# A change to a kernel

A Trainium2 kernel in raw Bass. Each change is traced through the code before it is run; then its result is given, and at the end why.

## The inputs

From the reference program:

~~~python
kernel_name = 'mk_decoder_postln_d2_seqx_r8_8f6f4b'
~~~

The reference program's inputs, by name, type and shape:

~~~text
x: float32 [4, 256, 128]
ctx_512: float32 [4, 256, 64]
L0_attn_W_qkv: float32 [384, 128]
L0_attn_W_out: float32 [128, 128]
L0_xattn_ln1_g: float32 [128]
L0_xattn_ln1_b: float32 [128]
L0_xattn_ln2_g: float32 [128]
L0_xattn_ln2_b: float32 [128]
L0_xattn_a1_wq: float32 [16, 128, 32]
L0_xattn_a1_wk: float32 [16, 128, 32]
L0_xattn_a1_wv: float32 [16, 128, 32]
L0_xattn_a1_li1_w: float32 [512, 128]
L0_xattn_a1_li1_b: float32 [128]
L0_xattn_a1_lnx_g: float32 [128]
L0_xattn_a1_lnx_b: float32 [128]
L0_xattn_a1_lny_g: float32 [128]
L0_xattn_a1_lny_b: float32 [128]
L0_xattn_a1_ln3_g: float32 [128]
L0_xattn_a1_ln3_b: float32 [128]
L0_xattn_a1_li2_w: float32 [128, 512]
L0_xattn_a1_li2_b: float32 [512]
L0_xattn_a1_li3_w: float32 [512, 128]
L0_xattn_a1_li3_b: float32 [128]
L0_xattn_a2_wq: float32 [16, 128, 32]
L0_xattn_a2_wk: float32 [16, 64, 32]
L0_xattn_a2_wv: float32 [16, 64, 32]
L0_xattn_a2_li1_w: float32 [512, 128]
L0_xattn_a2_li1_b: float32 [128]
L0_xattn_a2_lnx_g: float32 [128]
L0_xattn_a2_lnx_b: float32 [128]
L0_xattn_a2_lny_g: float32 [64]
L0_xattn_a2_lny_b: float32 [64]
L0_xattn_a2_ln3_g: float32 [128]
L0_xattn_a2_ln3_b: float32 [128]
L0_xattn_a2_li2_w: float32 [128, 512]
L0_xattn_a2_li2_b: float32 [512]
L0_xattn_a2_li3_w: float32 [512, 128]
L0_xattn_a2_li3_b: float32 [128]
L0_ffn_router_w: float32 [128, 16]
L0_ffn_router_b: float32 [16]
L0_ffn_w1: float32 [16, 128, 256]
L0_ffn_b1: float32 [16, 256]
L0_ffn_w2: float32 [16, 256, 128]
L0_ffn_b2: float32 [16, 128]
L1_attn_W_K: float32 [16, 64, 128]
L1_attn_W_Q: float32 [16, 64, 128]
L1_attn_W_V: float32 [16, 64, 128]
L1_attn_W_O: float32 [128, 1024]
L1_xattn_Wq: float32 [128, 128]
L1_xattn_bq: float32 [128]
L1_xattn_Wk: float32 [64, 128]
L1_xattn_bk: float32 [128]
L1_xattn_Wv: float32 [64, 128]
L1_xattn_bv: float32 [128]
L1_xattn_Wo: float32 [128, 128]
L1_xattn_bo: float32 [128]
L1_ffn_Wr: float32 [128, 8]
L1_ffn_W1: float32 [8, 128, 512]
L1_ffn_b1: float32 [8, 512]
L1_ffn_W2: float32 [8, 512, 128]
L1_ffn_b2: float32 [8, 128]
~~~

## The kernel

This version passes the check below. Parts that the changes do not touch are left out, as marked.

~~~python
import concourse.bass as bass
from concourse import mybir
from contextlib import ExitStack
import numpy as np
fp32 = mybir.dt.float32
bf16 = mybir.dt.bfloat16
f32r = mybir.dt.float32r
u32 = mybir.dt.uint32
ALU = mybir.AluOpType
ACT = mybir.ActivationFunctionType
AX = mybir.AxisListType
P = 128
NB, T, C, CC = 4, 256, 128, 64
TT = T // P
HEADS = 16
EPS = 1e-5
BUCKET = 64
HD0 = C // HEADS
# ... lines 19 to 38 left out
for _n, _w in [("ident", P), ("same_head", P), ("head_of", HEADS), ("later_key", 3 * P), ("earlier", P),
# ... lines 40 to 42 left out
def shape_constants():
    p, f = np.arange(P)[:, None], np.arange(P)[None, :]
    later = (p > f)
    parts = {
        "ident": p == f, "same_head": p // HD0 == f // HD0,
        "head_of": p // HD0 == np.arange(HEADS)[None, :],
# ... lines 49 to 63 left out
    "ctx": {"ctx_wk": (2 * CC, 512), "ctx_wv": (2 * CC, 512)},
    "a2": {"a2_wq": (C, 512), "a2_li1": (P, 512), "a2_li2": (C, 512), "a2_li3": (P, 512)},
    "m0": {"router": (C, E0), "ffn0_b2": (E0, C)},
    "l1": {"l1_wq": (C, 1024), "l1_wk": (C, 1024), "l1_wv": (C, 1024), "l1_wo": (P, 1024)},
    "lx": {"lx_wq": (C, C), "lx_wo": (P, 512)},
    "m1": {"router1": (C, E1), "ffn1_b2": (P, 4 * C)},
}
L1_IN_A1 = {"l1_wq": 0, "l1_wk": 1024, "l1_wv": 2048}
PARTS = 4
EXPERT_PARTS = {"ffn0_w1": E0 * I0 // PARTS, "ffn0_w2": 2 * E0 * C // PARTS,
                "ffn1_w1": E1 * I1 // PARTS, "ffn1_w2": 4 * E1 * C // PARTS}
ATTENTIONS = [
    dict(name="a1", d=32, scale=32 ** -0.5, kind="keep_later", wq="a1_wq", wk="a1_wk", wv="a1_wv", wo="a1_li1", group="a1"),
    dict(name="a2", d=32, scale=32 ** -0.5, kind="full", wq="a2_wq", wk="ctx_wk", wv="ctx_wv", wo="a2_li1", group="a2"),
    dict(name="l1", d=64, scale=1 / 8, kind="causal", wq="l1_wq", wk="l1_wk", wv="l1_wv", wo="l1_wo", group="l1"),
    dict(name="lx", d=32, scale=8 ** -0.5, kind="full", wq="lx_wq", wk="ctx_wk", wv="ctx_wv", wo="lx_wo", group="lx"),
]
A1, A2, L1, LX = range(4)
EXP_AND_LN = "natural_log_exp_and_others"
SHIFT_LAG = 9
TURN_AT, SUMS_AT, INVERT_AT, VALUES_AT, REFINE_AT, DIVIDE_AT = 6, 15, 16, 17, 17, 18
STACK_HEADS = 2 * NB * HEADS
OUT_AFTER = HEADS - UNIT + DIVIDE_AT + 1
UNIT_SLOTS = 6
FIRST = -14
UP_LAG = 2
M0_AT = STACK_HEADS + SHIFT_LAG
L1_AT = M0_AT + NB * E0 + UP_LAG
PAIRS = HEADS // 2
LAG = 3
# ... lines 94 to 99 stand in the diff
def context_step(b):
    return 20 if b < 2 else 9
def enter_at(b):
    return (FIRST + 8, HEADS - 10, 2 * HEADS - 9, 3 * HEADS - 10)[b]
def project_at(s):
    return HEADS * s - 8 if s else FIRST + 9
def values_step(s):
    return 17 if s == 0 else 14
def after_at(s):
    return HEADS * s + OUT_AFTER
def route_at(b):
    return after_at(NB + b) + 19 if b < 2 else after_at(2 * NB - 1) + 20
def settle_at(b):
    return M0_AT + E0 * (b + 1) + UP_LAG
def causal_in_at(b):
    return settle_at(b) + 5 if b < 2 else L1_AT + PAIRS * (b - 1) + 1
def causal_out_at(b):
    return L1_AT + PAIRS * b + 13
def cross_in_at(b):
    return L1_AT + PAIRS * b + 18 if b < 2 else LX_AT + HEADS * (b - 2) + 12
def cross_values_at(b):
    return LX_AT + HEADS * b + 4
def mix_at(b):
    return LX_AT + HEADS * b + OUT_AFTER
def head_of(slot):
    if 0 <= slot < STACK_HEADS:
        return slot
    if 0 <= slot - LX_AT < NB * HEADS:
        return STACK_HEADS + slot - LX_AT
    return None
# ... lines 130 to 132 left out
def stream_of(n):
    return n // HEADS if n < STACK_HEADS else LX * NB + (n - STACK_HEADS) // HEADS
def first_unit(s):
    return (s if s < 2 * NB else s - LX * NB + 2 * NB) * HEADS // UNIT
# ... lines 137 to 155 left out
    for slot in range(FIRST, LAST + 1):
# ... lines 157 to 159 left out
        back(slot)
def decoder(nc, A, out):
    ctx = ExitStack()
    with ctx:
        def sb(name, shape, dt=fp32):
            return ctx.enter_context(nc.sbuf_tensor(name, shape, dt))
        def sem(name):
            return ctx.enter_context(nc.semaphore(name))
        def per_batch(name, shape, n=NB, dt=fp32):
            return [sb(f"{name}{b}", shape, dt) for b in range(n)]
        W = {}
        for group, members in WEIGHTS.items():
            for n, (p, w) in members.items():
                if n not in L1_IN_A1 and group != "a1":
                    W[n] = sb("w_" + n, [p, w])
        a1_weights = sb("a1_weights", [P, 3072])
        for k, n in enumerate(WEIGHTS["a1"]):
            W[n] = a1_weights[:, 512 * k:512 * k + 512]
        for n, at in L1_IN_A1.items():
            W[n] = a1_weights[:, at:at + 1024]
        rows, cols, consts = sb("rows", [P, NROWS]), sb("cols", [P, NCOLS]), sb("consts", [P, NCONSTS])
        def row(n):
            return rows[:, ROWS[n][0]:ROWS[n][0] + ROWS[n][1]]
        def col(n, k=0, p=P):
            return cols[0:p, COLS[n][0] + k:COLS[n][0] + k + 1]
        def const(n):
            return consts[:, CONSTS[n][0]:CONSTS[n][0] + CONSTS[n][1]]
        ident = const("ident")
        pair_of16, later_pair16, first_of16, second_of16 = (sb(n, [P, P], bf16) for n in ("pair_of16", "later_pair16",
                                                                                         "first_of16", "second_of16"))
        X, R, Z, U = (per_batch(n, [P, TT, C]) for n in ("X", "R", "Z", "U"))
# ... lines 191 to 196 stand in the diff
        index8 = per_batch("index8_", [P, TT, 8], NB, u32)
        VB = [sb(f"VB{k}", [P, 2048]) for k in range(2)]
        OB = sb("OB", [P, 8, T])
        HE = sb("HE", [P, 2048])
        shift_cols = sb("shift_cols", [P, 4, TT, UNIT])
        shift_rows = sb("shift_rows", [P, 4, T], f32r)
        choice = shift_rows[3 * HD:3 * HD + UNIT, :, :]
        unit_sums, unit_inverse = sb("unit_sums", [P, 2, T]), sb("unit_inverse", [P, 2, T])
        negmax, sums, inverse = (sb(n, [P, 4, 4]) for n in ("negmax", "sums", "inverse"))
        arena_at = nc.sbuf_base() if callable(nc.sbuf_base) else nc.sbuf_base
        arena_at = -(-arena_at // 64) * 64
        sb("arena", [P, 20480 + 16])
        def arena(name, word, shape, dt=fp32):
            return nc.alloc_sbuf_tensor_at(name, shape, dt, offset=arena_at + 4 * word)
        place = [2048 * k for k in range(UNIT_SLOTS)]
        EXP_AT, PART_AT = 12288, 16384
        SQ = [arena(f"stacked_q{k}", place[k], [3 * HD + UNIT, UNIT, T], f32r) for k in range(UNIT_SLOTS)]
        SK = [arena(f"stacked_k{k}", place[k] + 1024, [3 * HD + UNIT, UNIT, T], f32r) for k in range(UNIT_SLOTS)]
        exps = arena("exps", EXP_AT, [P, EXPS, TT, T])
        halves = {n: arena(n, PART_AT + 1024 * k, [P, UNIT, T]) for k, n in enumerate(("q_hi", "q_lo", "k_hi", "k_lo"))}
        mask_parts = OB[:, 0:2, :].rearrange("p a b -> p (a b)")
        experts0 = [[arena(f"ffn0_w{k + 1}_{g}", place[2 + g] + 1024 * k, [P, 1024]) for k in range(2)] for g in range(PARTS)]
        hidden0 = [arena(f"hidden0_{k}", place[0] + 512 * k, [P, 2, T]) for k in range(4)]
        QC = [arena(f"causal_q{k}", (EXP_AT, PART_AT)[k], [P, PAIRS, T]) for k in range(2)]
        KC = [arena(f"causal_k{k}", (EXP_AT, PART_AT)[k] + 2048, [P, PAIRS, T]) for k in range(2)]
        PB = arena("causal_probs", place[0], [P, RING, 4, T])
        PT = arena("causal_turned", place[2], [P, TURNED, 2, 2 * T])
        LQ = [arena(f"packed_q{k}", place[4 + k], [P, UNIT, T], f32r) for k in range(2)]
        LK = [arena(f"packed_k{k}", place[4 + k] + 1024, [P, UNIT, T], f32r) for k in range(2)]
        compact = {"q_hi": YN[0], "q_lo": YN[1], "k_hi": U[0].rearrange("p t c -> p (t c)"),
                   "k_lo": U[1].rearrange("p t c -> p (t c)")}
# ... lines 228 to 242 left out
        def values(s, t, lo, hi):
            w = HEADS * ATTENTIONS[s // NB]["d"]
            return VB[s % 2][:, t * w + lo:t * w + hi]
        def cross_value(s, t, h):
            at = t * C + h * HD0
            return VB[s % 2][:, at:at + HD]
        work = [HE, arena("linear1", EXP_AT, [P, 2048]), HE, HE]
        QS, QN, K0B = ([carve(work[b], 256 * k, TT, C) for b in range(NB)] for k in range(3))
        V0B, CM = [carve(work[b], 768, TT, C + 1) for b in range(NB)], [carve(work[b], 1040, 3, C + HEADS) for b in range(NB)]
        QT, OT = ([carve(work[b], at, T) for b in range(NB)] for at in (1500, 1760))
        HB = [carve(HE, 1024 * k, 4, T) for k in range(2)]
        HX = [carve(HE, 512 * k, 8, SLOT) for k in range(4)]
        shifted0, expd0, combine0 = ([carve(small[b], at, TT, E0) for b in range(NB)] for at in (0, 32, 64))
        onehot0 = [carve(small[b], 96, TT, K0, E0) for b in range(NB)]
        combT = [Z[b][0:E0, :, :].rearrange("p t c -> p (t c)") for b in range(NB)]
        shifted1, expd1, chosen1 = ([carve(small[b], at, TT, E1) for b in range(NB)] for at in (0, 16, 32))
        onehot1 = [carve(small[b], 48, TT, 2, E1) for b in range(NB)]
        top8 = [carve(small[b], 224, TT, 8) for b in range(NB)]
        one, two = ([small[b][:, at:at + TT] for b in range(NB)] for at in (240, 242))
        SC = [ctx.enter_context(nc.psum_tensor(f"SC{k}", [P, 2, TT, T], fp32)) for k in range(2)]
        G = [ctx.enter_context(nc.psum_tensor(f"G{k}", [P, 512], fp32)) for k in range(2)]
        SM = ctx.enter_context(nc.psum_tensor("SM", [P, 512], fp32))
        SO = ctx.enter_context(nc.psum_tensor("SO", [P, 512], fp32))
        sc = [SC[k // 2][:, k % 2, :, :].rearrange("p t q -> p (t q)") for k in range(4)]
        RINGS = {"g": [g[:, :] for g in G], "unit": [SM[:, :]], "out": [SO[:, 0:T]], "up": sc[0:2],
                 "down": sc[2:4], "pair": [SO[:, :]]}
        bank_filled = {r: [sem(f"{r}_filled{k}") for k in range(len(banks))] for r, banks in RINGS.items()}
        bank_emptied = {r: [sem(f"{r}_emptied{k}") for k in range(len(banks))] for r, banks in RINGS.items()}
        weights_in = {group: sem("in_" + group) for group in WEIGHTS}
        consts_in, mask_parts_in, masks_made, tables_in = (sem(n) for n in ("consts_in", "mask_parts_in", "masks_made",
                                                                            "tables_in"))
        def per_batch_sem(name):
            return [sem(f"{name}{b}") for b in range(NB)]
# ... lines 276 to 282 stand in the diff
            per_batch_sem(n) for n in ("variance_ready", "rstd_ready", "z_ready", "u_ready", "bias_ready"))
        logits_shifted, logits_exp, chosen_ready, dispatch_ready, final_ready = (
            per_batch_sem(n) for n in ("logits_shifted", "logits_exp", "chosen_ready", "dispatch_ready", "final_ready"))
        keys_turned = per_batch_sem("keys_turned")
        hi_ready, compact_hi, compact_lo = (sem(n) for n in ("hi_ready", "compact_hi", "compact_lo"))
        packed_in, key_ones_in, packed_cleared = [sem(f"packed_in{u}") for u in range(4)], sem("key_ones_in"), sem("packed_cleared")
        stacked = [sem(f"stacked{k}") for k in range(UNIT_SLOTS)]
        choice_in = sem("choice_in")
        shifts_in = [sem(f"shifts_in{k}") for k in range(4)]
        experts_in = [[sem(f"experts{f}_in{g}") for g in range(PARTS)] for f in range(2)]
        shift_scores, head_max, head_scores, head_exp = (sem(n) for n in ("shift_scores", "head_max", "head_scores",
                                                                          "head_exp"))
        kept_ready, first_inverse, inverse_checked, sums_inverse = (
            sem(n) for n in ("kept_ready", "first_inverse", "inverse_checked", "sums_inverse"))
        scores_ready, max_ready, exp_ready, inverse_ready, probs_ready = (
            sem(n) for n in ("scores_ready", "max_ready", "exp_ready", "inverse_ready", "probs_ready"))
        hidden_ready = sem("hidden_ready")
        tile_number, tiles_of = {}, {r: 0 for r in RINGS}
        def bank_of(key):
            ring, n = tile_number[key]
            return ring, n % len(RINGS[ring]), n // len(RINGS[ring])
        def fill(pe, ring, key):
            tile_number[key] = (ring, tiles_of[ring])
            tiles_of[ring] += 1
            _, k, turn = bank_of(key)
            if turn >= 1:
                pe.wait_ge(bank_emptied[ring][k], turn)
            return RINGS[ring][k]
        def filled(key):
            ring, k, _ = bank_of(key)
            return bank_filled[ring][k], 1
        def wait_filled(eng, key):
            ring, k, turn = bank_of(key)
            eng.wait_ge(bank_filled[ring][k], turn + 1)
            return RINGS[ring][k]
        def emptied(key):
            ring, k, _ = bank_of(key)
            return bank_emptied[ring][k], 1
        def wait_emptied(eng, key):
            ring, k, turn = bank_of(key)
            eng.wait_ge(bank_emptied[ring][k], turn + 1)
# ... lines 324 to 328 left out
        with nc.Block() as block:
            @block.tensor
            def _(pe):
                mm = nc.tensor.matmul
                def transposed(key, src, width=C):
                    g = fill(pe, "g", key)
                    for t in range(TT):
                        last = nc.tensor.transpose(g[0:width, t * P:(t + 1) * P], src[:, t, :], ident)
                    last.then_inc(*filled(key))
# ... lines 338 to 340 left out
                def linear(b):
                    wait_weights(pe, "l0")
                    pe.wait_ge(turned_in[b], 16)
                    for t in range(TT):
                        g = fill(pe, "g", ("qkv", b, t))
                        mm(g[:, 0:3 * C], XN[b][:, t * P:(t + 1) * P], W["qkv"][:, :], start=True, stop=True)\
                            .then_inc(*filled(("qkv", b, t)))
# ... lines 348 to 350 left out
                    pe.wait_ge(ones_made, 2)
                    g = fill(pe, "g", ("ctx", b))
                    w, half = C + 1, slice(0, BUCKET)
                    mm(g[:, 0:w], K0B[b][half, 0, :], V0B[b][half, 0, :], start=True, stop=True)
                    mm(g[:, w:2 * w], K0B[b][:, 0, :], V0B[b][:, 0, :], start=True, stop=True)
                    mm(g[:, 2 * w:3 * w], K0B[b][:, 0, :], V0B[b][:, 0, :], start=True, stop=False)
                    mm(g[:, 2 * w:3 * w], K0B[b][half, 1, :], V0B[b][half, 1, :], start=False, stop=True)\
                        .then_inc(*filled(("ctx", b)))
# ... lines 359 to 365 left out
                    g = fill(pe, "g", ("num", b))
                    w = C + HEADS
                    for n in (1, 2, 3):
                        r, t = BUCKET * (n % 2), n // 2
                        last = mm(g[r:r + BUCKET, t * w:(t + 1) * w], QT[b][:, n * BUCKET:(n + 1) * BUCKET],
                                  CM[b][:, n - 1, :], start=True, stop=True)
                    last.then_inc(*filled(("num", b)))
# ... lines 373 to 378 left out
                    g = fill(pe, "g", ("wout", b))
                    for t in range(TT):
                        last = mm(g[:, t * C:(t + 1) * C], OT[b][:, t * P:(t + 1) * P], W["wout"][:, :], start=True, stop=True)
                    last.then_inc(*filled(("wout", b)))
# ... lines 383 to 389 left out
                def drawn(key, w, src, kr, m):
                    g = fill(pe, "g", key)
                    for k in range(2):
                        c = 2 * m + k
                        last = mm(g[:, k * T:(k + 1) * T], w[kr, c * P:(c + 1) * P], src[kr, :], start=True, stop=True)
                    last.then_inc(*filled(key))
                def drawn_values(key, src, w, kr, t, h=0):
                    g = fill(pe, "g", key)
                    mm(g[:, :], src[kr, t * P:(t + 1) * P], w[kr, h * 512:(h + 1) * 512], start=True, stop=True)\
                        .then_inc(*filled(key))
# ... lines 400 to 423 left out
                def project_out(s, t):
# ... lines 425 to 434 left out
                    g = fill(pe, "g", ("x", s, t))
                    for c in range(chunks):
                        last = mm(g[:, 0:C], OB[:, c0 + c, t * P:(t + 1) * P], W[at["wo"]][:, c * C:(c + 1) * C],
                                  start=c == 0, stop=c == chunks - 1)
                    last.then_inc(*filled(("x", s, t)))
                def after(s):
# ... lines 441 to 451 left out
                    for t in range(TT):
# ... lines 453 to 455 left out
                        g = fill(pe, "g", ("li3", s, t))
                        for c in range(4):
                            last = mm(g[:, 0:C], HB[s % 2][:, c, t * P:(t + 1) * P], W[name + "_li3"][:, c * C:(c + 1) * C],
                                      start=c == 0, stop=c == 3)
                        last.then_inc(*filled(("li3", s, t)))
# ... lines 461 to 463 left out
                    else:
# ... lines 465 to 469 left out
                        g = fill(pe, "g", ("r0", b))
                        for t in range(TT):
                            last = mm(g[:, t * E0:(t + 1) * E0], XN[b][:, t * P:(t + 1) * P], W["router"][:, :],
                                      start=True, stop=True)
                        last.then_inc(*filled(("r0", b)))
                def route(b):
                    yield 5
                    pe.wait_ge(chosen_ready[b], 1)
                    g = fill(pe, "g", ("cT", b))
                    for t in range(TT):
                        last = nc.tensor.transpose(g[0:E0, t * P:(t + 1) * P], combine0[b][:, t, :], ident)
                    last.then_inc(*filled(("cT", b)))
                    yield 6
                    wait_emptied(pe, ("cT", b))
                    g = fill(pe, "g", ("b2", b))
                    for t in range(TT):
                        last = mm(g[:, t * C:(t + 1) * C], combT[b][:, t * P:(t + 1) * P], W["ffn0_b2"][:, :],
                                  start=True, stop=True)
                    last.then_inc(*filled(("b2", b)))
# ... lines 489 to 509 left out
                def cross_in(b):
                    s = LX * NB + b
                    wait_weights(pe, "lx", "ctx")
                    wait_emptied(pe, ("T", b, 7))
                    g = fill(pe, "g", ("kq", s))
                    mm(g[:, 0:T], W["ctx_wk"][CC:P, 0:C], CTXT[b][CC:P, :], start=True, stop=True)
                    mm(g[:, T:2 * T], W["lx_wq"][:, :], XN[b][:, :], start=True, stop=True).then_inc(*filled(("kq", s)))
                    yield 1
                def cross_values(b):
                    s = LX * NB + b
                    g = fill(pe, "g", ("v", s))
                    for t in range(TT):
                        last = mm(g[:, t * C:(t + 1) * C], CTXT[b][CC:P, t * P:(t + 1) * P], W["ctx_wv"][CC:P, 0:C],
                                  start=True, stop=True)
                    last.then_inc(*filled(("v", s)))
                    yield 1
                def head_products(n):
                    s, U_, k = stream_of(n), n // UNIT, n % UNIT
                    if n == STACK_HEADS:
                        pe.wait_ge(exp_ready, NB * PAIRS)
                    if n >= 2:
                        pe.wait_ge(head_max, n - 1)
                    if n < STACK_HEADS:
                        if k == 0:
                            pe.wait_ge(stacked[U_ % UNIT_SLOTS], 96 * (U_ // UNIT_SLOTS + 1))
                        q, kk = SQ[U_ % UNIT_SLOTS][0:3 * HD, k, :], SK[U_ % UNIT_SLOTS][0:3 * HD, k, :]
                    else:
                        if k == 0:
                            pe.wait_ge(packed_in[U_ % 4], 16 * 6 * (s % NB + 1))
                        if n == STACK_HEADS:
                            pe.wait_ge(key_ones_in, 16 * 2)
                        r, c = slice(HD * k, HD * k + HD - 1), U_ % 4
                        q, kk = LQ[s % 2][r, c, :], LK[s % 2][r, c, :]
# ... lines 543 to 548 stand in the diff
                    for t in range(TT):
                        last = nc.tensor.transpose(g[0:UNIT, t * P:(t + 1) * P], shift_cols[:, U_ % 4, t, :], ident)
                    last.then_inc(*filled(("M", U_)))
                def transposed_products(n):
                    s, U_, k = stream_of(n), n // UNIT, n % UNIT
                    if n == 0:
                        pe.wait_ge(choice_in, 16 * UNIT_SLOTS)
                    if k == 0:
                        pe.wait_ge(shifts_in[U_ % 4], 16 * (U_ // 4 + 1))
                    if n >= 2:
                        pe.wait_ge(head_exp, n - 1)
                    if n < STACK_HEADS:
                        q, kk = SQ[U_ % UNIT_SLOTS][:, k, :], SK[U_ % UNIT_SLOTS][:, k, :]
                    else:
                        r, c = slice(HD * k, HD * k + HD), U_ % 4
                        q, kk = LQ[s % 2][r, c, :], LK[s % 2][r, c, :]
                    for t in range(TT):
                        last = mm(SC[1][:, n % 2, t, :], kk[:, t * P:(t + 1) * P], q, start=True, stop=True)
                    last.then_inc(head_scores, 1)
                ones = const("later_key")[:, P:P + HD]
                def unit_sum(U_):
                    n = UNIT * U_
                    g = fill(pe, "unit", ("S", U_))
                    if stream_of(n) // NB == A1:
                        pe.wait_ge(head_exp, n + UNIT)
                        for kt in range(TT):
                            for k in range(UNIT):
                                last = mm(g[HD * k:HD * k + HD, 0:T], ones, exps[:, (n + k) % EXPS, kt, :],
                                          start=kt == 0, stop=kt == TT - 1)
                    else:
                        pe.wait_ge(kept_ready, n + UNIT)
                        for k in range(UNIT):
                            last = mm(g[HD * k:HD * k + HD, 0:T], ones,
                                      kept[(n + k) % EXPS].rearrange("p t q -> p (t q)"), start=True, stop=True)
                    last.then_inc(*filled(("S", U_)))
                def unit_values(U_):
                    n = UNIT * U_
                    s = stream_of(n)
                    h0 = n % HEADS
# ... lines 588 to 594 left out
                    g = fill(pe, "out", ("O", U_))
# ... lines 596 to 600 left out
                    for first, end, kt, q0, w, masked in parts:
                        for k in range(UNIT):
# ... lines 603 to 605 left out
                            last = mm(g[HD * k:HD * k + HD, q0:q0 + w], v, src, start=first, stop=end)
                    last.then_inc(*filled(("O", U_)))
                def up0(i):
# ... lines 609 to 615 left out
                    g = fill(pe, "up", ("up", i))
                    for f in range(2):
                        at = (e % 4) * I0 + f * P
                        last = mm(g[:, f * T:(f + 1) * T], experts0[e // 4][0][:, at:at + P], XN[b][:, :],
                                  start=True, stop=True)
                    last.then_inc(*filled(("up", i)))
                def down0(i):
# ... lines 623 to 626 left out
                    g = fill(pe, "down", ("down", i))
                    for t in range(TT):
                        for f in range(2):
                            at = (2 * (e % 4) + f) * C
                            last = mm(g[:, t * C:(t + 1) * C], hidden0[i % 4][:, f, t * P:(t + 1) * P],
                                      experts0[e // 4][1][:, at:at + C], start=f == 0, stop=f == 1)
                    last.then_inc(*filled(("down", i)))
                def pair_scores(i):
                    b, c = divmod(i, PAIRS)
# ... lines 636 to 648 left out
                    for t in range(TT):
                        qs, w = slice(t * P, (t + 1) * P), (t + 1) * P
                        for j, r in enumerate(halves_of):
                            mm(s[:, j, t, 0:w], QC[b % 2][r, c, qs], KC[b % 2][r, c, 0:w], start=True, stop=False)
                        for of, later in ((pair_of16, later_pair16), (first_of16, second_of16)):
                            for j, r in enumerate(halves_of):
                                last = mm(s[:, j, t, qs], of[r, :], later[r, :], start=False, stop=of is first_of16)
                    last.then_inc(scores_ready, 1)
                def transpose_probs(i):
                    pe.wait_ge(probs_ready, i + 1)
                    for j in range(2):
                        g = fill(pe, ("unit", "g")[j], ("PT", i, j))
# ... lines 661 to 663 left out
                        last.then_inc(*filled(("PT", i, j)))
                def pair_values(u):
                    s = L1 * NB + u // 4
                    for i in (2 * u, 2 * u + 1):
                        for j in range(2):
                            wait_emptied(pe, ("PT", i, j))
# ... lines 670 to 675 left out
                    g = fill(pe, "pair", ("OC", u))
                    for side in ((0, 1), (2, 3)):
                        for first, kt, at_col, q0, width in CAUSAL_PARTS:
                            for k in side:
                                i, j = 2 * u + k // 2, k % 2
                                h, r, half = 2 * (i % PAIRS) + j, 64 * j, (k // 2) * T
                                last = mm(g[r:r + 64, half + q0:half + q0 + width], values(s, kt, h * 64, (h + 1) * 64),
                                          PT[:, i % TURNED, j, at_col:at_col + width], start=first, stop=not first)
                    last.then_inc(*filled(("OC", u)))
                def mix(b):
# ... lines 686 to 694 left out
                    g = fill(pe, "g", ("r1", b))
                    for t in range(TT):
                        last = mm(g[:, t * E1:(t + 1) * E1], XN[b][:, t * P:(t + 1) * P], W["router1"][:, :],
                                  start=True, stop=True)
                    last.then_inc(*filled(("r1", b)))
                    yield 12
                    pe.wait_ge(chosen_ready[b], 2)
                    g = fill(pe, "g", ("pos", b))
                    mm(g[:, 0:E1], const("earlier"), chosen1[b][:, 0, :], start=True, stop=True)
                    mm(g[:, E1:2 * E1], const("later_key")[:, P:2 * P], chosen1[b][:, 0, :], start=True, stop=False)
                    mm(g[:, E1:2 * E1], const("earlier"), chosen1[b][:, 1, :], start=False, stop=True)\
                        .then_inc(*filled(("pos", b)))
                    yield 15
                    pe.wait_ge(dispatch_ready[b], 1)
                    g = fill(pe, "g", ("buf", b))
                    for t in range(TT):
                        last = mm(g[:, :], X[b][:, t, :], PM[:, t, :, :].rearrange("p e s -> p (e s)"),
                                  start=t == 0, stop=t == TT - 1)
                    last.then_inc(*filled(("buf", b)))
                    for m in range(5):
                        if m < 4:
# ... lines 716 to 720 left out
                            g = fill(pe, "g", ("up1", b, m))
                            for k in range(2):
                                e = 2 * m + k
                                for f in range(4):
                                    to, at = (4 * k + f) * SLOT, k * I1 + f * P
                                    last = mm(g[:, to:to + SLOT], experts1[m][0][:, at:at + P],
                                              BUF[:, e * SLOT:(e + 1) * SLOT], start=True, stop=True)
                            last.then_inc(*filled(("up1", b, m)))
                        yield 17 + 2 * m
                        if m < 2:
                            pe.wait_ge(dispatch_ready[b], 2)
                            g = fill(pe, "g", ("PWT", b, m))
                            for k in range(2):
                                for t in range(TT):
                                    p2 = 2 * (2 * m + k)
                                    last = nc.tensor.transpose(
                                        g[:, k * T + t * P:k * T + (t + 1) * P],
                                        PW[:, t, p2:p2 + 2, :].rearrange("p e s -> p (e s)"), ident)
                            last.then_inc(*filled(("PWT", b, m)))
                        if m >= 1:
                            pe.wait_ge(hidden_ready, 4 * b + m)
                            g = fill(pe, "g", ("y", b, m - 1))
                            for f in range(4):
                                for k in range(2):
                                    at = (4 * k + f) * C
                                    last = mm(g[k * SLOT:(k + 1) * SLOT, 0:C], HX[m - 1][:, 4 * k + f, :],
                                              experts1[m - 1][1][:, at:at + C], start=f == 0, stop=f == 3)
                            last.then_inc(*filled(("y", b, m - 1)))
                    for t in range(TT):
                        yield 27 + t
                        for m in range(2):
                            wait_emptied(pe, ("PWT", b, m))
                        for m in range(4):
                            wait_emptied(pe, ("y", b, m))
                        g = fill(pe, "g", ("comb", b, t))
                        for m in range(4):
                            last = mm(g[:, 0:C], PWT[:, m, t * P:(t + 1) * P], YB[:, m, :], start=m == 0, stop=m == 3)
                        last.then_inc(*filled(("comb", b, t)))
# ... lines 759 to 764 stand in the diff
                        up0(slot - M0_AT)
                    if 0 <= slot - L1_AT < NB * PAIRS:
                        pair_scores(slot - L1_AT)
                def back(slot):
                    if unit_of(slot, SUMS_AT) is not None:
                        unit_sum(unit_of(slot, SUMS_AT))
                    if unit_of(slot, VALUES_AT) is not None:
                        unit_values(unit_of(slot, VALUES_AT))
                    if head_of(slot - SHIFT_LAG) is not None:
                        transposed_products(head_of(slot - SHIFT_LAG))
                    if 0 <= slot - M0_AT - UP_LAG < NB * E0:
                        down0(slot - M0_AT - UP_LAG)
                    i = slot - L1_AT - LAG
                    if 0 <= i < NB * PAIRS:
                        transpose_probs(i)
                    if 3 <= i < NB * PAIRS + 2 and i % 2 == 1:
                        pair_values(i // 2 - 1)
                through_slots(front, sides(linear, enter, project, after, route, settle, causal_in, causal_out, cross_in,
                                           cross_values, mix), back)
            @block.scalar
            def _(act):
                fn = nc.scalar.activation
                def copied(key, dst, src, scale=1.0):
                    g = wait_filled(act, key)
                    fn(dst, src(g), ACT.Copy, scale=scale).then_inc(*emptied(key))
                def affine(key, dst, g_name, b_name, p=P):
                    g = wait_filled(act, key)
                    fn(dst[0:p, :], g[0:p, 0:T], ACT.Identity, scale=col(g_name, p=p), bias=col(b_name, p=p))\
                        .then_inc(*emptied(key))
                def tokens_turned(b, n):
# ... lines 795 to 816 left out
                def enter(b):
# ... lines 818 to 821 left out
                    fn(XN[b][:, :], g[:, 0:T], ACT.Identity, scale=col("a1_lnx_g"), bias=col("a1_lnx_b"))\
                        .then_inc(*emptied(("T", b, 1)))
# ... lines 824 to 835 left out
                def after(s):
# ... lines 837 to 841 left out
                    for m in range(2):
# ... lines 843 to 846 left out
                        last.then_inc(*emptied(("li2", s, m)))
# ... lines 848 to 900 left out
                def shifts_turned(U_):
                    g = wait_filled(act, ("M", U_))
                    fn(shift_rows[0:UNIT, U_ % 4, :], g[0:UNIT, 0:T], ACT.Copy).then_inc(*emptied(("M", U_)))
                def gelu_up(i):
# ... lines 905 to 911 left out
                    last.then_inc(*emptied(("up", i)))
                def pair_exponentials(i):
                    if i >= RING:
                        wait_filled(act, ("PT", i - RING, 1))
# ... lines 916 to 922 left out
                def sums_drawn(U_):
# ... lines 924 to 927 left out
                    fn(unit_inverse[:, U_ % 2, :], g[:, 0:T], ACT.Ln).then_inc(*emptied(("S", U_)))
# ... lines 929 to 939 left out
                def front(slot):
# ... lines 941 to 944 left out
                    if slot == LX_AT:
                        nc.scalar.preload_act_table_set(EXP_AND_LN)
                    if 0 <= slot - L1_AT < NB * PAIRS:
                        pair_exponentials(slot - L1_AT)
                def back(slot):
# ... lines 950 to 956 left out
                    if 0 <= i < NB * PAIRS:
                        copied(("PT", i, 1), PT[:, i % TURNED, 1, 0:3 * P], lambda g: g[:, 0:3 * P])
                    if 3 <= i < NB * PAIRS + 2 and i % 2 == 1:
# ... lines 960 to 967 left out
            def _(dve):
# ... lines 969 to 1002 left out
                def residual(key, dst, other):
                    g = wait_filled(dve, key)
                    v.tensor_tensor(dst[:, :, :], g[:, 0:TT * C].rearrange("p (t c) -> p t c", c=C),
                                    other[:, :, :], ALU.add).then_inc(*emptied(key))
                    wait_emptied(dve, key)
                def residual_part(key, b, t, other):
                    g = wait_filled(dve, key)
                    v.tensor_tensor(R[b][:, t, :], g[:, 0:C], other[:, t, :], ALU.add).then_inc(*emptied(key))
                    wait_emptied(dve, key)
# ... lines 1012 to 1022 left out
                def linear(b):
                    for t in range(TT):
                        g = wait_filled(dve, ("qkv", b, t))
                        dve.wait_ge(kv_drawn[b], t + 1)
                        m = small[b][:, t * HEADS:(t + 1) * HEADS]
                        link(v.tensor_reduce(m, heads(g[:, 0:C]), axis=AX.X, op=ALU.max))
                        v.tensor_tensor(heads(QS[b][:, t, :]), heads(g[:, 0:C]),
                                        m.unsqueeze(2).to_broadcast([P, HEADS, HD0]), ALU.subtract)\
                            .then_inc(*emptied(("qkv", b, t)))
# ... lines 1032 to 1038 left out
                    v.tensor_tensor(heads(flat), heads(flat), s.unsqueeze(2).to_broadcast([P, TT * HEADS, HD0]),
# ... lines 1040 to 1046 left out
                    v.tensor_tensor(CM[b][:, :, C:C + HEADS], prod[:, :, C:C + 1].to_broadcast([P, 3, HEADS]),
                                    const("head_of").unsqueeze(1).to_broadcast([P, 3, HEADS]), ALU.mult)\
                        .then_inc(*emptied(("ctx", b)))
                    yield 3
                    g = wait_filled(dve, ("num", b))
                    dve.wait_ge(z_zeroed, b + 1)
                    for t, r0 in ((0, BUCKET), (1, 0)):
                        tile = g[r0:P, t * (C + HEADS):(t + 1) * (C + HEADS)]
                        s, r = small[b][r0:P, 96:112], small[b][r0:P, 112:128]
                        link(v.tensor_scalar(s, tile[:, C:C + HEADS], 1e-6, None, ALU.max))
                        link(v.reciprocal(r, s))
                        last = v.tensor_tensor(heads(Z[b][r0:P, t, :]), heads(tile[:, 0:C]),
                                               r.unsqueeze(2).to_broadcast([P - r0, HEADS, HD0]), ALU.mult)
                        if t == 0:
                            link(last)
                    last.then_inc(*emptied(("num", b)))
# ... lines 1063 to 1083 left out
                def project(s):
                    at = ATTENTIONS[s // NB]
                    for n, side in enumerate(("k", "q")):
                        for m in range(2):
# ... lines 1088 to 1091 left out
                            v.scalar_tensor_tensor(
# ... lines 1093 to 1095 left out
                                op0=ALU.mult, op1=ALU.subtract).then_inc(*emptied((side, s, m)))
                    for t in range(TT):
                        yield values_step(s) + t
                        g = wait_filled(dve, ("v", s, t))
                        v.tensor_copy(values(s, t, 0, 512), g[:, :]).then_inc(*emptied(("v", s, t)))
                def after(s):
# ... lines 1102 to 1124 left out
                    else:
# ... lines 1126 to 1128 left out
                        v.tensor_tensor(shifted0[b], g[:, 0:TT * E0].rearrange("p (t e) -> p t e", e=E0),
                                        row("router_b").unsqueeze(1).to_broadcast([P, TT, E0]), ALU.add)\
                            .then_inc(*emptied(("r0", b)))
# ... lines 1132 to 1170 left out
                def causal_in(b):
                    s = L1 * NB + b
                    for m in range(4):
                        yield m
                        g = wait_filled(dve, ("k", s, m))
                        v.tensor_copy(KC[b % 2][:, 2 * m:2 * m + 2, :].rearrange("p a b -> p (a b)"), g[:, :])\
                            .then_inc(*emptied(("k", s, m)))
                    for t in range(TT):
                        yield 6 + t
                        g = wait_filled(dve, ("v", s, t, 1))
                        v.tensor_copy(values(s, t, 512, 1024), g[:, :]).then_inc(*emptied(("v", s, t, 1)))
# ... lines 1182 to 1188 left out
                def cross_in(b):
# ... lines 1190 to 1198 left out
                    last.then_inc(*emptied(("kq", LX * NB + b)))
                    yield 1
                def cross_values(b):
                    s = LX * NB + b
                    g = wait_filled(dve, ("v", s))
                    v.tensor_tensor(VB[s % 2][:, 0:TT * C].rearrange("p (t c) -> p t c", c=C),
                                    g[:, 0:TT * C].rearrange("p (t c) -> p t c", c=C), over_tiles(row("bv")), ALU.add)\
                        .then_inc(*emptied(("v", s)))
                    yield 1
                def mix(b):
# ... lines 1209 to 1218 left out
                    v.tensor_copy(shifted1[b], g[:, 0:TT * E1].rearrange("p (t e) -> p t e", e=E1))\
                        .then_inc(*emptied(("r1", b)))
# ... lines 1221 to 1232 left out
                    v.scalar_tensor_tensor(shifted1[b].rearrange("p t e -> p (t e)"), g[:, 0:TT * E1], 1.0,
                                           chosen1[b].rearrange("p t e -> p (t e)"), op0=ALU.add, op1=ALU.mult)\
                        .then_inc(*emptied(("pos", b)))
# ... lines 1236 to 1249 left out
                    for m in range(5):
                        if m < 4:
# ... lines 1252 to 1254 left out
                            v.tensor_tensor(HX[m], g.rearrange("p (a s) -> p a s", s=SLOT),
                                            b1.unsqueeze(2).to_broadcast([P, 8, SLOT]), ALU.add)\
                                .then_inc(*emptied(("up1", b, m)))
                        if m >= 1:
                            yield 17 + 2 * m
                            g = wait_filled(dve, ("y", b, m - 1))
                            v.tensor_tensor(YB[:, m - 1, :], g[:, 0:C], W["ffn1_b2"][:, (m - 1) * C:m * C], ALU.add)\
                                .then_inc(*emptied(("y", b, m - 1)))
# ... lines 1263 to 1287 left out
                def divide(U_):
# ... lines 1289 to 1291 left out
                    v.scalar_tensor_tensor(OB[:, 4 * (s % 2) + U_ % 4, :], g, -1.0, unit_inverse[:, U_ % 2, :],
                                           op0=ALU.mult, op1=ALU.mult).then_inc(*emptied(("O", U_)))
                def weighted(i):
# ... lines 1295 to 1301 left out
                    last.then_inc(*emptied(("down", i)))
                def front(slot):
# ... lines 1304 to 1308 left out
                    if 0 <= i < NB * PAIRS:
                        pair_maxima(i)
                    if 0 <= i - 1 < NB * PAIRS:
                        pair_inverses(i - 1)
                def back(slot):
                    if unit_of(slot, REFINE_AT) is not None:
                        refine(unit_of(slot, REFINE_AT))
                    if unit_of(slot, DIVIDE_AT) is not None:
                        divide(unit_of(slot, DIVIDE_AT))
                    if 0 <= slot - M0_AT - UP_LAG < NB * E0:
                        weighted(slot - M0_AT - UP_LAG)
                    i = slot - L1_AT - LAG
                    if 0 <= i < NB * PAIRS:
                        if i >= TURNED:
                            wait_filled(dve, ("OC", (i - TURNED) // 2))
                        g = wait_filled(dve, ("PT", i, 0))
                        v.tensor_copy(PT[:, i % TURNED, 0, 0:3 * P], g[:, 0:3 * P]).then_inc(*emptied(("PT", i, 0)))
                through_slots(front, sides(linear, nothing, project, after, route, settle, causal_in, causal_out, cross_in,
                                           cross_values, mix), back)
            @block.gpsimd
            def _(pool):
                v = nc.gpsimd
                norms, links = [0] * NB, [0]
                def link(ins):
                    links[0] += 1
                    ins.then_inc(pool_chain, 1)
                    pool.wait_ge(pool_chain, links[0])
                def inverse_deviation(b, w=TT):
                    norms[b] += 1
                    pool.wait_ge(variance_ready[b], norms[b])
                    v.tensor_tensor(rstd[b][:, 0:w], variance[b][:, 0:w], const("minus_half")[:, 0:w], ALU.pow)\
                        .then_inc(rstd_ready[b], 1)
                def plus_row(dst, src, name):
                    pool.wait_ge(tables_in, 32)
                    return v.tensor_tensor(dst[:, :, :], src[:, :, :], row(name).unsqueeze(1).to_broadcast([P, TT, C]),
                                           ALU.add)
                for b in range(2):
# ... lines 1346 to 1351 stand in the diff
                    inverse_deviation(b, 2 * TT)
                    yield 6
                    inverse_deviation(b)
                    yield context_step(b)
                    inverse_deviation(b)
                def after(s):
                    a, b = divmod(s, NB)
                    pool.wait_ge(u_ready[b], a + 1)
                    plus_row(BIASED[b % 2], U[b], ("a1_li1_b", "a2_li1_b")[a]).then_inc(bias_ready[b], 1)
                    yield 2
                    inverse_deviation(b)
                    yield 7
                    link(plus_row(U[b], U[b], ("a1_li3_b", "a2_li3_b")[a]))
                    if a == A2:
                        link(v.tensor_tensor(U[b][:, :, :], U[b][:, :, :], X[b][:, :, :], ALU.add))
                    wait_emptied(pool, ("x", s, 1))
                    v.tensor_tensor(U[b][:, :, :], U[b][:, :, :], R[b][:, :, :], ALU.add).then_inc(bias_ready[b], 1)
                    yield 14
                    inverse_deviation(b)
                    if a == A1:
                        yield 17
                        inverse_deviation(b)
                def settle(b):
                    inverse_deviation(b)
                    yield 0
                def causal_out(b):
                    yield 1
                    inverse_deviation(b)
                def mix(b):
                    pool.wait_ge(z_ready[b], 7)
# ... lines 1382 to 1418 left out
                def front(slot):
# ... lines 1420 to 1424 left out
                    if 0 <= slot - L1_AT - 1 < NB * PAIRS:
# ... lines 1426 to 1434 left out
            def _(sp):
# ... lines 1436 to 1499 left out
                def cross_in(b):
                    s = LX * NB + b
                    for u in range(4):
                        yield 1 + u if b < 2 else 2 + 4 * u
                        wait_emptied(sp, ("kq", s))
                        if b >= 2:
                            sp.wait_ge(head_scores, STACK_HEADS + HEADS * (b - 2) + UNIT * (u + 1))
# ... lines 1507 to 1514 left out
                def front(slot):
                    if unit_of(slot, TURN_AT) is not None:
                        place_shifts(unit_of(slot, TURN_AT))
                    for g in range(PARTS):
# ... lines 1519 to 1527 left out
                        if slot == LX_AT + 8 + 4 * g:
                            wait_filled(sp, ("PT", NB * PAIRS - 1, 1))
# ... lines 1530 to 1534 left out
def arranged(x, ctx_512, **w):
# ... lines 1536 to 1539 left out
    def padded(a):
        out = np.zeros((*a.shape[:-1], HEADS, 32), a.dtype)
        out[..., :HD0] = a.reshape(*a.shape[:-1], HEADS, HD0)
# ... lines 1543 to 1575 left out
    table = np.zeros((P, NCOLS), x.dtype)
# ... lines 1577 to 1593 left out
~~~

## The check

Each version is built for the chip and then run in the instruction-level simulator with its race detector on. The run must end, and the outputs must be finite and agree with the reference within bounds. A version can fail by a data race, a semaphore race, a deadlock, NaN or inf, wrong values, a read of memory that it has not written, or a refusal by the build. The simulator fills memory that was never written with NaN and refuses most reads of bytes that still belong to an earlier tile.

## Change 1, to the kernel above

~~~diff
--- before.py
+++ after.py
@@ -94,6 +94,7 @@
 RING = LAG + 1
 TURNED = 4
 LX_AT = L1_AT + NB * PAIRS
+OCCUPIED = (LX_AT + 4, LX_AT + 47)
 LAST = LX_AT + HEADS * (NB - 1) + OUT_AFTER + 31
 def linear_at(b):
     return (FIRST, FIRST + 1, FIRST + 9, 10)[b]
@@ -191,6 +192,7 @@
         BIASED = per_batch("BIASED", [P, TT, C], 2)
         XN, YN = per_batch("XN", [P, T]), per_batch("YN", [P, T], 2)
         CTX, CTXT = per_batch("CTX", [P, TT, CC]), per_batch("CTXT", [P, T])
+        zeros = sb("zeros", [P, C + HEADS])
         stats, moments = per_batch("stats", [P, TT, 6]), per_batch("moments", [P, TT, 2])
         variance, rstd = per_batch("variance", [P, 2 * TT]), per_batch("rstd", [P, 2 * TT])
         small = per_batch("small", [P, 256])
@@ -276,7 +278,7 @@
         turned_in, x_in, ctx_in = (per_batch_sem(n) for n in ("turned_in", "x_in", "ctx_in"))
         out_stored, choice_made = sem("out_stored"), sem("choice_made")
         dve_chain, pool_chain = sem("dve_chain"), sem("pool_chain")
-        ones_made, z_zeroed = sem("ones_made"), sem("z_zeroed")
+        ones_made, z_zeroed, zeros_made = sem("ones_made"), sem("z_zeroed"), sem("zeros_made")
         kv_drawn, q_exp, q_normal, context_ready = (per_batch_sem(n) for n in ("kv_drawn", "q_exp", "q_normal",
                                                                                "context_ready"))
         variance_ready, rstd_ready, z_ready, u_ready, bias_ready = (
@@ -543,6 +545,8 @@
                     for t in range(TT):
                         last = mm(SC[0][:, n % 2, t, :], q[:, t * P:(t + 1) * P], kk, start=True, stop=True)
                     last.then_inc(shift_scores, 1)
+                def occupy():
+                    mm(SM[:, T:T + C + HEADS], zeros[:, 0:C], zeros[:, :], start=True, stop=True)
                 def turn_shifts(U_):
                     pe.wait_ge(head_max, UNIT * U_ + UNIT)
                     g = fill(pe, "unit", ("M", U_))
@@ -759,6 +763,11 @@
                 def front(slot):
                     if head_of(slot) is not None:
                         head_products(head_of(slot))
+                    if slot == OCCUPIED[0]:
+                        pe.wait_ge(zeros_made, 1)
+                        wait_emptied(pe, ("PT", NB * PAIRS - 1, 0))
+                    if OCCUPIED[0] <= slot < OCCUPIED[1]:
+                        occupy()
                     if unit_of(slot, TURN_AT) is not None:
                         turn_shifts(unit_of(slot, TURN_AT))
                     if 0 <= slot - M0_AT < NB * E0:
@@ -1346,6 +1355,7 @@
                     v.memset(V0B[b][:, :, C:C + 1], 1.0).then_inc(ones_made, 1)
                 for b in range(NB):
                     v.memset(Z[b][0:BUCKET, 0, :], 0.0).then_inc(z_zeroed, 1)
+                v.memset(zeros[:, :], 0.0).then_inc(zeros_made, 1)
                 pool.wait_ge(consts_in, 16)
                 def linear(b):
                     yield 5
~~~

### Trace

1. Hunks in order.
- `OCCUPIED = (LX_AT + 4, LX_AT + 47)`: a slot range of 43 slots.
- `zeros = sb("zeros", [P, C + HEADS])`: 144 fp32, 576 bytes per partition, allocated before `arena`.
- New semaphore `zeros_made`.
- `occupy()`: a TensorE matmul into `SM[:, 256:400]`, `start=True, stop=True`, with no increment.
- PE `front`: at `OCCUPIED[0]`, waits on `zeros_made` and on `("PT", 31, 0)` emptied; `occupy()` in every slot of the range.
- GpSimd: memset of `zeros`, incrementing `zeros_made`.

2. Operands. lhsT `zeros[:, 0:128]` is 128×128 and rhs is 128×144, both fp32 in SBUF. The output is 128 partitions × 144 fp32, bytes 1024 to 1600 of `SM`, inside one 2 KiB bank. The memset targets SBUF, legal for GpSimd. `pe.wait_ge(zeros_made, 1)` precedes the first `occupy()`, so `zeros` is written before it is read.

3. Can the new waits hang? The memset stands before `pool.wait_ge(consts_in, 16)` and waits on nothing. `transpose_probs(i)` runs in `back` at slot `L1_AT + LAG + i`. For i = 31 that is L1_AT + 34 = LX_AT + 2, since LX_AT = L1_AT + 32. So the key `("PT", 31, 0)` is registered before slot LX_AT + 4. VectorE empties it in its own `back` of slot LX_AT + 2, which depends on PE work already issued. Both waits can be met.

4. Who else uses the `SM` bank in the range? `SM` is the single bank of ring `"unit"`. `("PT", i, 0)` uses columns 0:384, overlapping 256:400, and the new wait covers its last reader. In the cross-attention phase the ring also carries `("M", U_)` from `turn_shifts` and `("S", U_)` from `unit_sum`, both in columns 0:256. Their readers are on ScalarE: `fn(shift_rows[0:UNIT, ...], g[0:UNIT, 0:T], ACT.Copy).then_inc(*emptied(("M", U_)))` and `fn(unit_inverse[...], g[:, 0:T], ACT.Ln).then_inc(*emptied(("S", U_)))`.

5. Do these fall inside the range? `unit_of` is left out. `head_of` maps slot LX_AT + n to cross head n, `UNIT` is 4 by `U_ % 4` over 16 heads, and `TURN_AT` = 6, `SUMS_AT` = 15. `turn_shifts` waits for `head_max >= UNIT*U_ + UNIT`, so it trails its unit's heads by a few slots. With a unit every four heads, M tiles recur every four slots from about LX_AT + 6 (6, 10, ... 46), and S tiles from about LX_AT + 15. An exact offset differing by a few slots still leaves many inside LX_AT + 4 to LX_AT + 46.

6. Is `occupy()` ordered against those reads? It does not call `fill`, so it never waits on `bank_emptied["unit"]`.
- First case, slot LX_AT + 6: `head_products`, `occupy()`, then `turn_shifts` fills M and increments `unit_filled0`. ScalarE then reads `SM[0:4, 0:256]`.
- Slot LX_AT + 7: `head_products(n)` waits `head_max >= n - 1`, which is VectorE progress on scores, and `packed_in` only when k == 0. `occupy()` follows.
- Between the two, `back` of LX_AT + 6 has no sum, value or transposed product for a cross head yet (`SHIFT_LAG` = 9). The wait on `shifts_in`, which would follow the ScalarE copy, comes only at LX_AT + 9.
- The side streams between `front` and `back` are partly left out. Their printed waits concern ring `"g"` tiles. Such a wait would order the M copy only if it covered, directly or through another engine, that copy or later ScalarE work, in every affected slot.
No printed line puts the ScalarE read before the next `occupy()`.

7. Middle and late trips. `unit_sum` fills S in `back`, and the next slot's `occupy()` follows after `head_products` alone. Its `head_max` wait comes from VectorE's `front`, and no printed line ties it to the `Ln` read of that S tile. The pattern repeats up to slot LX_AT + 46.

8. Do disjoint columns make it safe? The Trainium skill, "PSUM — Partial Sum Buffer", states that two engines on one bank × quadrant collide even at different addresses, and that guarding must go by bank × quadrant. `occupy()` writes all four quadrants, including quadrant 0 that the M copy reads and all those the `Ln` reads. This is a bank conflict between a TensorE write and a ScalarE read.

9. Remaining places. `start=True` clears the written bits of the bank, but `unit_sum` issues its whole group within one call, so no open group is cut; the data in 0:256 stays. Space grows by 576 bytes and one semaphore, and the total cannot be formed from the printed sizes. `zeros_made` has one increment and one wait.

10. Weighing. The waits can be met, operands are legal and values are untouched in columns 0:256. A refusal for space would come first, but nothing printed points to it. The unordered TensorE write into the `SM` bank, alongside ScalarE reads of M and S tiles, recurs across about 40 slots and should be met first, near LX_AT + 7. The forecast is a PSUM bank conflict reported as a data race. The doubt is whether left-out waits order every case, or whether the detector judges by bytes.

Verdict before the run: it fails with a data race (chance of passing: 24 in 100).

### Result

The version failed with a data race.

~~~text
PsumBankConflict: PSUM bank conflict (core 0): Activation READ(SM) and the earlier PE WRITE(SM) both use PSUM bank 6, partitions 0-31, and nothing orders them: the earlier instruction is PE instruction #2734 and engine Activation is only synchronized with PE instructions through #2723.
Prior Instruction I-4343 :  PE Matmult out=[dt.float32@SM_set+256:[[512, 128], [1, 144]]] in=[dt.float32@zeros_set:[[144, 128], [1, 144]], dt.float32@zeros_set:[[144, 128], [1, 128]]] start_tensor_calc=True stop_tensor_calc=True tile_size=(128, 128) tile_position=(0, 0) 
Current Instruction I-7229 : ACT Activation wait:S[unit_filled0]>=97 out=[dt.float32r@shift_rows_set:[[1024, 4], [1, 256]]] in=[dt.float32@SM_set:[[512, 4], [1, 256]], 0, 1, 0] func=ActivationFunctionType.Copy  update:S[unit_emptied0]++1
~~~

## Trying a fix

Step 6 found it: PE #2734 is an `occupy()`; `unit_filled0>=97`, after 32 M, 32 S and 32 PT fills, is `("M", 32)`, synchronizing Activation only through #2723. The repair must write a bank already freed: `SC[0][:, n % 2]`, ahead of head n's own products.

~~~diff
--- before.py
+++ after.py
@@ -546,6 +546,7 @@
                         last = mm(SC[0][:, n % 2, t, :], q[:, t * P:(t + 1) * P], kk, start=True, stop=True)
                     last.then_inc(shift_scores, 1)
-                def occupy():
-                    mm(SM[:, T:T + C + HEADS], zeros[:, 0:C], zeros[:, :], start=True, stop=True)
+                def occupy(n):
+                    pe.wait_ge(head_max, n - 1)
+                    mm(SC[0][:, n % 2, 0, 0:C + HEADS], zeros[:, 0:C], zeros[:, :], start=True, stop=True)
                 def turn_shifts(U_):
                     pe.wait_ge(head_max, UNIT * U_ + UNIT)
@@ -762,11 +763,10 @@
                         last.then_inc(*filled(("comb", b, t)))
                 def front(slot):
+                    if slot == OCCUPIED[0]:
+                        pe.wait_ge(zeros_made, 1)
+                    if OCCUPIED[0] <= slot < OCCUPIED[1]:
+                        occupy(head_of(slot))
                     if head_of(slot) is not None:
                         head_products(head_of(slot))
-                    if slot == OCCUPIED[0]:
-                        pe.wait_ge(zeros_made, 1)
-                        wait_emptied(pe, ("PT", NB * PAIRS - 1, 0))
-                    if OCCUPIED[0] <= slot < OCCUPIED[1]:
-                        occupy()
                     if unit_of(slot, TURN_AT) is not None:
                         turn_shifts(unit_of(slot, TURN_AT))
~~~

Each zero product now follows the `head_max` wait that already guards head n's writes to that bank, and precedes the product carrying `shift_scores`. Head n then overwrites every column, so values stay. No new count or space appears, and the repeated wait cannot hang where the old one did not. The remaining risk is a full-array product before a row-tile product in one bank, which `("ctx", b)` already does. Chance of passing: 92 in 100.

The patched version passed the check.

The pass confirms that the wait on `head_max` before head n also frees `SC[0][:, n % 2]` for the zero product; it shows nothing of a chip, where the patched version was not run. The lines that read `SC[0]` in this phase and raise `head_max` are left out, so this rests on the run. The patch cures the fault: no printed write outside the `"unit"` ring reaches `SM`. It gives up the place behind `head_products`, so each zero product now stands in the queue before that head's own products. The two hunks were tested together.

## Why change 1 failed

The deciding rule is in the message and in the Trainium skill, "PSUM — Partial Sum Buffer": two engines on one bank × quadrant collide even at disjoint columns. A chip would be harmed when the two overlap: status 1004 and mostly wrong data for the colliding read. Before the change, each printed PE write to `SM` in this phase went through `fill`, which waits until the previous tile is emptied.

The trace in hindsight. Steps 6 and 8 decided it: `occupy()` bypasses `fill`, and disjoint columns do not separate engines within a bank × quadrant. Step 5 guessed the offsets of the left-out `unit_of` ("from about LX_AT + 6"), and the slots LX_AT + 6 and LX_AT + 7 named in steps 6 and 10 rest on that guess; the message gives no slot. Step 6 also rested on partly left-out side streams. It said that their printed waits concern ring `"g"` tiles, but `mix` also waits on `chosen_ready`, `dispatch_ready` and `hidden_ready`. Step 7 put the next `occupy()` after `head_products` alone, but `transposed_products` follows `unit_sum` in the same `back` and waits on `head_exp`; no printed line makes that wait cover the `Ln` read. The result settles three doubts: no left-out wait orders that copy, the detector judges by bank and quadrant, and the space fits. The conflict with the `Ln` read of S tiles in step 7 is likely, but no run showed it; the patched version removes it too, since the zero products no longer write `SM`.

To carry over. When a matmul is added into unused columns of a PSUM bank that ScalarE or VectorE also uses, check that at every issue it is ordered against each of their accesses to a bank × quadrant it writes: after the earlier ones, by the ring's emptied semaphore or another wait that covers them, and before the later ones, by a count that they wait for; disjoint columns in one bank × quadrant give no protection.
